# A change to a kernel

A Trainium2 kernel in raw Bass. Each change is traced through the code before it is run; then its result is given, and at the end why.

## The inputs

From the reference program:

~~~python
kernel_name = 'mk_xattn_ffn_d2_seqx_r8_79aa1a'
~~~

The reference program's inputs, by name, type and shape:

~~~text
x: float32 [32, 128, 128]
ctx_1024: float32 [32, 128, 128]
mask_Bx1xSxS2_ik0: int32 [32, 1, 128, 128]
L0_xattn_Wqkv: float32 [384, 128]
L0_xattn_Wout: float32 [128, 128]
L0_xattn_b_out: float32 [128]
L0_xattn_Wgate: float32 [128, 128]
L0_xattn_b_gate: float32 [128]
L0_xattn_gamma: float32 [128]
L0_xattn_beta: float32 [128]
L0_ffn_wqkv: float32 [2, 128, 1536]
L0_ffn_q_scale: float32 [2, 64]
L0_ffn_k_scale: float32 [2, 64]
L0_ffn_wo: float32 [2, 512, 128]
L0_ffn_ln_g: float32 [2, 128]
L0_ffn_ln_b: float32 [2, 128]
L0_ffn_w1: float32 [2, 128, 682]
L0_ffn_b1: float32 [2, 682]
L0_ffn_w2: float32 [2, 341, 128]
L0_ffn_b2: float32 [2, 128]
L1_xattn_Wq: float32 [128, 128]
L1_xattn_bq: float32 [128]
L1_xattn_Wk: float32 [128, 128]
L1_xattn_bk: float32 [128]
L1_xattn_Wv: float32 [128, 128]
L1_xattn_bv: float32 [128]
L1_xattn_Wo: float32 [128, 128]
L1_xattn_bo: float32 [128]
L1_ffn_gate_w: float32 [128, 8]
L1_ffn_gate_b: float32 [8]
L1_ffn_sw1: float32 [128, 128]
L1_ffn_sb1: float32 [128]
L1_ffn_sw2: float32 [128, 128]
L1_ffn_sb2: float32 [128]
L1_ffn_w1: float32 [8, 128, 128]
L1_ffn_b1: float32 [8, 128]
L1_ffn_w2: float32 [8, 128, 128]
L1_ffn_b2: float32 [8, 128]
~~~

## The kernel

This version passes the check below. Parts that the changes do not touch are left out, as marked.

~~~python
from contextlib import ExitStack
import concourse.bass as bass
import numpy as np
from concourse import mybir
F32 = mybir.dt.float32
BF16 = mybir.dt.bfloat16
I32 = mybir.dt.int32
U32 = mybir.dt.uint32
ALU = mybir.AluOpType
ACT = mybir.ActivationFunctionType
AX = mybir.AxisListType
P = 128
NSEQ = 32
PAIRS = NSEQ // 2
GROUP = 4
STEPS = NSEQ // GROUP // 2
NH, ND = 16, 8
WH, WD = 8, 64
# ... lines 19 to 25 left out
CF = {}
# ... lines 27 to 32 left out
CB = {}
# ... lines 34 to 40 left out
class Chain:
    def __init__(self, eng, sem, step, per_step):
        self.eng, self.sem, self.base, self.per_step, self.n = eng, sem, step * per_step, per_step, 0
    def tag(self, ins):
        ins.then_inc(self.sem, 1)
        self.n += 1
    def wait(self):
        self.eng.wait_ge(self.sem, self.base + self.n)
    def end(self):
        assert self.n == self.per_step, (self.n, self.per_step)
def slot_head(slot):
    return 8 * (slot // 8) + 2 * (slot % 4) + slot % 8 // 4
def within(p, count):
    return not isinstance(p, int) or 0 <= p < count
def wait_of(eng, sem, p, per_step, k):
    if not isinstance(p, int) or p >= 0:
        eng.wait_ge(sem, p * per_step + k)
def run_steps(eng, step, count, ahead, behind):
    for it in range(-ahead, behind):
# ... lines 60 to 62 left out
    for it in range(count - ahead, count + behind):
        step(it)
def narrow_stage(nc, g, first):
    tag = "n1_" if first else "n2_"
    with ExitStack() as ctx:
        def sb(name, shape, dt):
            return ctx.enter_context(nc.sbuf_tensor(tag + name, shape, dt))
        def ps(name, shape, dt):
            return ctx.enter_context(nc.psum_tensor(tag + name, shape, dt))
# ... lines 72 to 75 left out
        x_all, z_all, ctx_all, cf, cb = g["x"], g["z"], g["ctx"], g["cf"], g["cb"]
        xn_all = z_all
        ident, identb = cf[:, CF["ident"]], cb[:, CB["ident"]]
# ... lines 79 to 88 left out
        z_in = [sb(f"z_in{u}", [P, 2, P], F32) for u in range(2)]
        xT = [sb(f"xT{u}", [P, 2, P], F32) for u in range(2)]
# ... lines 91 to 95 left out
        qT = [sb(f"qT{u}", [P, NH // 2, P], BF16) for u in range(2)]
        kT = [sb(f"kT{u}", [P, NH // 2, P], BF16) for u in range(2)]
        v_next = [sb(f"v_next{u}", [P, P], F32) for u in range(2)]
        vaug = [sb(f"vaug{u}", [P, NH, 32], F32) for u in range(2)]
        negmax = [sb(f"negmax{u}", [P, NH], F32) for u in range(2)]
        negrest = [sb(f"negrest{u}", [P, NH], F32) for u in range(2)]
        shift = [sb(f"shift{u}", [P, 2, NH], BF16) for u in range(2)]
        shiftT = [sb(f"shiftT{u}", [2 * NH, P], BF16) for u in range(2)]
        prob = [sb(f"prob{u}", [P, NH, P], F32) for u in range(2)]
        oT = [sb(f"oT{u}", [P, 4, P], F32) for u in range(2)]
        rsum = [sb(f"rsum{u}", [P, NH], F32) for u in range(2)]
        att = [sb(f"att{u}", [P, P], F32) for u in range(2)]
        attT = [sb(f"attT{u}", [P, P], F32) for u in range(2)]
        aoT = [sb(f"aoT{u}", [P, P], F32) for u in range(2)]
        gate = [sb(f"gate{u}", [P, P], F32) for u in range(2)]
# ... lines 111 to 116 left out
        front = [ps(f"front{u}", [P, 512], F32) for u in range(2)]
        tile = [ps(f"tile{u}", [P, 1024], F32) for u in range(2)]
        obank = [ps(f"obank{u}", [P, 512], F32) for u in range(2)]
        stats_ready, rstd_ready = sem("stats_ready"), sem("rstd_ready")
        z_ready, ctx_ready = sem("z_ready"), sem("ctx_ready")
        zT_ready, xT_ready, qkv_ready, v_ready = sem("zT_ready"), sem("xT_ready"), sem("qkv_ready"), sem("v_ready")
        rot_ready, split_ready, vaug_ready = sem("rot_ready"), sem("split_ready"), sem("vaug_ready")
        stackT_ready, qT_ready, kT_ready = sem("stackT_ready"), sem("qT_ready"), sem("kT_ready")
        scores_ready, max_done = sem("scores_ready"), sem("max_done")
        shift_ready, shiftT_psum, shiftT_ready = sem("shift_ready"), sem("shiftT_psum"), sem("shiftT_ready")
        shifted_ready, exp_done, pv_ready = sem("shifted_ready"), sem("exp_done"), sem("pv_ready")
        oT_ready, o_ready, att_ready = sem("oT_ready"), sem("o_ready"), sem("att_ready")
        attT_psum, attT_ready, ao_ready, aoT_ready = sem("attT_psum"), sem("attT_ready"), sem("ao_ready"), sem("aoT_ready")
        gate_psum, gate_ready, x_done = sem("gate_psum"), sem("gate_ready"), sem("x_done")
        ones_set = sem("ones_set")
        dve_norm, dve_rot, dve_shift, dve_out = sem("dve_norm"), sem("dve_rot"), sem("dve_shift"), sem("dve_out")
# ... lines 133 to 141 left out
        def _(dve):
# ... lines 143 to 165 left out
            def norm_again(p, ch):
# ... lines 167 to 170 left out
                wait_of(dve, zT_ready, p - 1, 2, 2)
                for u in range(2):
                    dve.tensor_scalar(z_in[u][:, 1, :], ctx_all[:, 2 * p + u, :], mv[:, u, 1, 0:1],
                                      rstd[:, 2 * u + 1:2 * u + 2], ALU.subtract,
                                      ALU.mult).then_inc(ctx_ready, 1)
# ... lines 176 to 185 left out
            def normed(p):
                dve.wait_ge(rstd_ready, p * NORMS + NORMS)
                wait_of(dve, zT_ready, p - 1, 2, 2)
                source = xn_all if first else x_all
                for u in range(2):
                    dve.tensor_scalar(z_in[u][:, 0, :], source[:, 2 * p + u, :], mv[:, u, 0, 0:1],
                                      rstd[:, 2 * u:2 * u + 1], ALU.subtract, ALU.mult).then_inc(z_ready, 1)
            def rotate(p, u, ch):
                if first and isinstance(p, int) and p == 0:
# ... lines 195 to 197 left out
                qk = front[u][:, 0:2 * P]
                if first:
# ... lines 200 to 203 left out
                        cf[:, CF["rope_s"]].rearrange("p (h t r) -> p h t r", t=2, r=4), ALU.mult))
                    ch.wait()
                    dve.tensor_tensor(rot[u][:, :], rot[u][:, :], rot_b[u][:, :], ALU.add).then_inc(rot_ready, 1)
                else:
                    ch.tag(dve.tensor_tensor(rot[u][:, :], qk, g["row_n2"][:, 0:2 * P], ALU.add))
                    ch.wait()
# ... lines 210 to 234 stand in the diff
                ch.tag(dve.reciprocal(rsum[u][:, :], o[:, :, ND]))
                ch.wait()
# ... lines 237 to 242 stand in the diff
                    if first:
                        xn = xn_all[:, 2 * p + u, :]
                        dve.wait_ge(gate_ready, p * 2 + u + 1)
                        ch.tag(dve.tensor_tensor(with_out[u][:, :], obank[u][:, 256:384], g["row_n1"][:, 0:P],
                                                 ALU.add))
                        ch.wait()
                        ch.tag(dve.tensor_tensor(mix[u][:, 0, :], with_out[u][:, :], xn, ALU.subtract))
                        ch.wait()
                        ch.tag(dve.scalar_tensor_tensor(out=mix[u][:, 1, :], in0=gate[u][:, :], scalar=1.0,
# ... lines 252 to 257 left out
                    else:
                        dve.wait_ge(ao_ready, p * 2 + u + 1)
                        ch.tag(dve.tensor_tensor(mix[u][:, 0, :], obank[u][:, P:2 * P], g["row_n2"][:, 3 * P:4 * P],
# ... lines 261 to 263 left out
            def z_norm_stats(p):
                ch = Chain(dve, dve_z, p, 1)
                dve.wait_ge(x_done, p * 2 + 2)
                settle(dve, g["passed"])
                for u in range(2):
                    last = dve.bn_stats(z_stats[:, u, :], x_all[:, 2 * p + u, :])
                ch.tag(last)
                ch.wait()
                settle(dve, g["passed"])
                for u in range(2):
                    last = dve.bn_aggr(z_mv[:, u, :], z_stats[:, u, :])
                last.then_inc(z_stats_ready, 1)
                ch.end()
            def z_normed(p):
                dve.wait_ge(z_rstd_ready, p + 1)
                for u in range(2):
                    dve.tensor_scalar(z_all[:, 2 * p + u, :], x_all[:, 2 * p + u, :], z_mv[:, u, 0:1],
                                      z_rstd[:, u:u + 1], ALU.subtract, ALU.mult)
            def step(it):
                norm, project, attend, after = it + 2, it + 1, it, it - 1
# ... lines 284 to 319 stand in the diff
            run_steps(dve, step, PAIRS, 2, 2)
        @block.gpsimd
        def _(pool):
            if first:
                pool.memset(g["ones_row"][:, :], 1.0).then_inc(g["set_up"], 1)
                pool.memset(g["minus_half"][:, :], -0.5).then_inc(g["set_up"], 1)
# ... lines 326 to 337 left out
            def inverse_deviation(p, n, ch):
                pool.wait_ge(stats_ready, p * NORMS + n + 1)
                settle(pool, g["passed"])
                of = slice(0, 2 if first else 1)
# ... lines 342 to 345 left out
            def split(p, u, ch):
                wait_of(pool, stackT_ready, p - 1, 2, u + 1)
# ... lines 348 to 381 left out
            def step(it):
                norm, project = it + 2, it + 1
                if within(it, PAIRS):
                    for u in range(2):
                        pool.wait_ge(v_ready, it * 2 + u + 1)
                        wait_of(pool, pv_ready, it - 1, 2, u + 1)
                        settle(pool, g["passed"])
                        by_head = lambda ap: ap.rearrange("p (h r) -> p h r", r=ND)
                        if first:
# ... lines 391 to 394 left out
                if within(norm, PAIRS):
                    ch_norm = Chain(pool, pool_norm, norm, NORMS)
                    inverse_deviation(norm, 0, ch_norm)
                if within(project, PAIRS):
                    ch_split = Chain(pool, pool_split, project, 8)
                    split(project, 0, ch_split)
                if within(norm, PAIRS) and first:
                    inverse_deviation(norm, 1, ch_norm)
                if within(project, PAIRS):
                    split(project, 1, ch_split)
                    ch_split.end()
                if within(it - 1, PAIRS):
                    z_inverse_deviation(it - 1)
                if within(norm, PAIRS):
                    ch_norm.end()
            run_steps(pool, step, PAIRS, 2, 1)
        @block.scalar
        def _(act):
            if first:
                act.wait_ge(g["tables_loaded"], g["tables_count"])
            def take_values(p, u):
# ... lines 416 to 471 stand in the diff
            if first:
                pe.wait_ge(g["tables_loaded"], g["tables_count"])
                pe.wait_ge(g["set_up"], 3)
            def stack_pair(u, h):
                rows = slice(SLOT * (h % 2), SLOT * (h % 2) + SLOT)
# ... lines 477 to 483 stand in the diff
                        last = pe.transpose(into[:, pair * P:(pair + 1) * P],
                                            stack[u][:, which, 2 * pair:2 * pair + 2, :]
                                            .rearrange("p h s -> p (h s)"), identb)
                last.then_inc(stackT_ready, 1)
            def transpose_inputs(p, u):
                pe.wait_ge(z_ready, p * 2 + u + 1)
                pe.wait_ge(ctx_ready, p * 2 + u + 1)
                wait_of(pe, rot_ready, p - 1, 2, u + 1)
                pe.transpose(front[u][:, 0:P], z_in[u][:, 0, :], ident)
                pe.transpose(front[u][:, P:2 * P], z_in[u][:, 1, :], ident).then_inc(zT_ready, 1)
            def project_inputs(p, u):
                pe.wait_ge(xT_ready, p * 2 + u + 1)
                for which, at in ((0, 0), (1, P), (1, 2 * P)):
                    last = pe.matmul(front[u][:, at:at + P], xT[u][:, which, :], wqkv[:, at:at + P], start=True,
                                     stop=True)
                last.then_inc(qkv_ready, 1)
            def scores(p, u, c):
                if c == 0:
# ... lines 502 to 508 stand in the diff
                                  heads(g["neg_mask"][:, 2 * p + u, :]), start=True, stop=False,
                                  skip_group_check=True)
                for j in range(8):
                    slot = 4 * (j % 2) + j // 2
                    q, k = stack_pair(u, slot_head(8 * c + slot))
                    last = pe.matmul(tile[u][:, P * slot:P * (slot + 1)], q, k, start=first, stop=True,
                                     skip_group_check=True)
                last.then_inc(scores_ready, 1)
            def shifted_scores(p, u, c):
# ... lines 518 to 524 stand in the diff
                        for t in range(3):
                            pe.matmul(bank, identb, heads(bias3[:, t, :]), start=(t == 0), stop=False,
                                      skip_group_check=True)
                    else:
                        pe.matmul(bank, identb, heads(g["neg_maskT"][:, 2 * p + u, :]), start=True, stop=False,
                                  skip_group_check=True)
                for j in range(8):
                    slot = 4 * (j % 2) + j // 2
                    q, k = stack_pair(u, slot_head(8 * c + slot))
                    pe.matmul(tile[u][:, P * slot:P * (slot + 1)], k, q, start=False, stop=False,
                              skip_group_check=True)
                for slot in range(8):
                    last = pe.matmul(tile[u][:, P * slot:P * (slot + 1)], pick[:, 8 * c + slot, :],
                                     shiftT[u][:, :], start=False, stop=True, skip_group_check=True)
                last.then_inc(shifted_ready, 1)
            def values(p, u, c):
                if c == 0:
# ... lines 542 to 548 stand in the diff
                    last = pe.matmul(obank[u][row:row + 32, P * (h // 4):P * (h // 4) + P], vaug[u][:, h, :],
                                     prob[u][:, slot, :], start=True, stop=True)
                return last
            def turn_back(p, u):
                pe.wait_ge(oT_ready, p * 2 + u + 1)
                for n in range(4):
                    last = pe.transpose(obank[u][:, n * P:(n + 1) * P], oT[u][:, n, :], ident)
                last.then_inc(o_ready, 1)
            def transpose_attended(p, u):
                pe.wait_ge(att_ready, p * 2 + u + 1)
                pe.transpose(obank[u][:, 0:P], att[u][:, :], ident).then_inc(attT_psum, 1)
            def project_attended(p, u):
                pe.wait_ge(attT_ready, p * 2 + u + 1)
                if first:
                    pe.matmul(obank[u][:, 2 * P:3 * P], attT[u][:, :], wout, start=True, stop=True)
                    pe.matmul(obank[u][:, P:2 * P], wout, attT[u][:, :], start=True,
                              stop=True).then_inc(ao_ready, 1)
                else:
                    pe.matmul(obank[u][:, P:2 * P], attT[u][:, :], wout, start=True,
                              stop=True).then_inc(ao_ready, 1)
            def project_gate(p, u):
                pe.wait_ge(aoT_ready, p * 2 + u + 1)
                pe.matmul(obank[u][:, 384:512], g["ones_row"][0:1, :], g["row_n1"][0:1, P:2 * P], start=True,
# ... lines 572 to 622 stand in the diff
def mask_stage(nc, g):
    N = 2 * GROUP
    with ExitStack() as ctx:
        row_max = ctx.enter_context(nc.sbuf_tensor("mk_row_max", [P, NSEQ], F32))
        mask = ctx.enter_context(nc.sbuf_tensor("mk_mask", [P, NSEQ, P], I32))
        turned = [ctx.enter_context(nc.psum_tensor(f"mk_turned{k}", [P, 512], F32)) for k in range(NSEQ // N)]
# ... lines 629 to 640 left out
        def _(dve):
# ... lines 642 to 645 left out
            for k, seqs in enumerate(parts):
                dve.wait_ge(neg_mask_ready, k + 1)
                dve.tensor_reduce(row_max[:, seqs], g["neg_mask"][:, seqs, :], AX.X, ALU.max).then_inc(
                    row_max_ready, 1)
            dve.wait_ge(row_max_ready, NSEQ // N)
            dve.tensor_scalar(g["q_scale"][:, :, 0], row_max[:, :], 0.0, float(ND) ** -0.5, ALU.is_equal, ALU.mult)
# ... lines 652 to 677 left out
def wide_stage(nc, g, layer, s, glu):
    with ExitStack() as ctx:
        def sb(name, shape, dt):
            return ctx.enter_context(nc.sbuf_tensor("w_" + name, shape, dt))
        def ps(name, shape, dt):
            return ctx.enter_context(nc.psum_tensor("w_" + name, shape, dt))
        z_all, cf, cb = g["z"], g["cf"], g["cb"]
        ident, identb = cf[:, CF["ident"]], cb[:, CB["ident"]]
# ... lines 686 to 702 left out
        negmax = [sb(f"negmax{u}", [P, WH], F32) for u in range(2)]
        prob = [sb(f"prob{u}", [P, WH, P], F32) for u in range(2)]
# ... lines 705 to 707 left out
        attT = [sb(f"attT{u}", [P, 4, P], F32) for u in range(2)]
# ... lines 709 to 711 left out
        obank = ps("obank", [P, 512], F32)
        block = ctx.enter_context(nc.Block())
        n0 = layer * PAIRS
        def wait(eng, name, p, per_step, k):
            if not isinstance(p, int) or p >= 0:
                eng.wait_ge(s[name], (n0 + p) * per_step + k)
# ... lines 718 to 724 left out
        def _(dve):
# ... lines 726 to 758 left out
            def row_max(p, u):
                wait(dve, "scores_ready", p, 2, u + 1)
                dve.tensor_reduce(negmax[u][:, :], tile[u][:, :].rearrange("p (h k) -> p h k", h=WH), AX.X,
                                  ALU.max, negate=True).then_inc(s["max_ready"], 1)
            def divide(p, u):
                for half in range(2):
                    slots = slice(4 * half, 4 * half + 4)
                    wait(dve, "exp_done", p, 4, 2 * u + half + 1)
                    dve.reciprocal(inv_sum[u][:, slots], row_sum[u][:, slots]).then_inc(s["inv_sum_ready"], 1)
                    wait(dve, "inv_sum_ready", p, 4, 2 * u + half + 1)
                    dve.tensor_tensor(prob[u][:, slots, :], prob[u][:, slots, :],
                                      inv_sum[u][:, slots].unsqueeze(2).broadcast_to([P, 4, P]),
                                      ALU.mult).then_inc(s["prob_ready"], 1)
# ... lines 772 to 775 left out
            def add_to_z(p, u):
                wait(dve, "out_ready", p, 2, u + 1)
                zb = z_all[:, 2 * p + u, :]
                dve.tensor_tensor(zb, zb, obank[:, 0:P], ALU.add).then_inc(s["z_done"], 1)
            def step(it):
                project, after = it + 1, it - 1
                is_now, is_next, is_last = within(it, PAIRS), within(project, PAIRS), within(after, PAIRS)
# ... lines 783 to 811 left out
        def _(pool):
# ... lines 813 to 824 left out
            def take_values(p, u):
                wait(pool, "v_ready", p, 2, u + 1)
                wait(pool, "pv_ready", p - 1, 2, u + 1)
                settle(pool, g["passed"])
                pool.tensor_scalar(value[u][:, :, :].rearrange("p h r -> p (h r)"), v_next[u][:, :], 1.0, 0.0,
                                   ALU.mult, ALU.add).then_inc(s["v_taken"], 1)
# ... lines 831 to 837 left out
            def step(it):
# ... lines 839 to 841 left out
                is_now, is_next = within(it, PAIRS), within(project, PAIRS)
# ... lines 843 to 857 left out
        def _(act):
            act.wait_ge(s["edge_ready"], 2 * layer + 2)
            settle(act, g["passed"])
            def copy_z(p, u):
                act.activation(zc[u][:, :], z_all[:, 2 * p + u, :], ACT.Copy).then_inc(s["zc_ready"], 1)
            def shift_tokens(p, u):
                wait(act, "zT_ready", p, 1, 1)
                at = P * u
                act.activation(hT[u][0:WD, :], v_bank[0:WD, at:at + P], ACT.Copy)
                act.activation(hT[u][WD:P, 1:P], v_bank[WD:P, at:at + P - 1], ACT.Copy).then_inc(s["hT_ready"], 1)
            def take_qk(p, u):
                wait(act, "qk_ready", p, 2, u + 1)
                wait(act, "rot_ready", p - 1, 2, u + 1)
                act.activation(raw[u][:, :], qk_bank[:, :], ACT.Copy).then_inc(s["raw_ready"], 1)
                act.activation(square[u][:, :], qk_bank[:, :], ACT.Square).then_inc(s["square_ready"], 1)
            def take_v(p, u):
                wait(act, "v_psum", p, 2, u + 1)
                wait(act, "v_taken", p - 1, 2, u + 1)
                act.activation(v_next[u][:, :], v_bank[:, :], ACT.Copy).then_inc(s["v_ready"], 1)
            def take_qkT(p, u):
                wait(act, "qkT_psum", p, 2, u + 1)
                act.activation(qkT[u][:, :, :].rearrange("p h k -> p (h k)"), tile[u][:, :],
                               ACT.Copy).then_inc(s["qkT_ready"], 1)
            def exponentials(p, u, half):
                wait(act, "max_ready", p, 2, u + 1)
                for slot in range(4 * half, 4 * half + 4):
                    last = act.activation(prob[u][:, slot, :], tile[u][:, slot * P:(slot + 1) * P], ACT.Exp,
                                          bias=negmax[u][:, slot:slot + 1], accum_out=row_sum[u][:, slot:slot + 1])
                last.then_inc(s["exp_done"], 1)
            def take_second_probT(p):
                wait(act, "probT_psum", p, 2, 2)
                act.activation(probT[1][:, :, :].rearrange("p h q -> p (h q)"), tile[1][:, :], ACT.Copy).then_inc(
                    s["second_probT_ready"], 1)
            def take_attT(p, u):
                wait(act, "pv_ready", p, 2, u + 1)
                act.activation(attT[u][:, :, :].rearrange("p c q -> p (c q)"), obank[:, :],
                               ACT.Copy).then_inc(s["attT_ready"], 1)
            def step(it):
                project, after = it + 1, it - 1
                is_now, is_next, is_last = within(it, PAIRS), within(project, PAIRS), within(after, PAIRS)
# ... lines 898 to 930 left out
        def _(pe):
# ... lines 932 to 934 left out
            def transpose_z(p):
# ... lines 936 to 939 left out
                last.then_inc(s["zT_ready"], 1)
# ... lines 941 to 959 left out
            def scores(p, u):
                wait(pe, "qkT_ready", p, 2, u + 1)
                for half in range(2):
                    bank = tile[u][:, 512 * half:512 * half + 512]
                    pe.matmul(bank, identb, band.unsqueeze(1).broadcast_to([P, 4, P]), start=True, stop=False,
                              skip_group_check=True)
                for j in range(8):
                    slot = 4 * (j % 2) + j // 2
                    h = slot_head(slot)
                    rows = slice(WD * (h % 2), WD * (h % 2) + WD)
                    last = pe.matmul(tile[u][:, P * slot:P * (slot + 1)], qkT[u][rows, h // 2, :],
                                     qkT[u][rows, WH // 2 + h // 2, :], start=False, stop=True,
                                     skip_group_check=True)
                last.then_inc(s["scores_ready"], 1)
# ... lines 974 to 979 left out
            def times_values(p, u):
# ... lines 981 to 990 left out
                last.then_inc(s["pv_ready"], 1)
            def project_attended(p, u):
                wait(pe, "attT_ready", p, 2, u + 1)
                for c in range(4):
                    last = pe.matmul(obank[:, 0:P], attT[u][:, c, :], wo[:, c, :], start=(c == 0), stop=(c == 3))
                last.then_inc(s["out_ready"], 1)
            def step(it):
                project, after = it + 1, it - 1
                is_now, is_next, is_last = within(it, PAIRS), within(project, PAIRS), within(after, PAIRS)
# ... lines 1000 to 1044 left out
    sp.dma_start(g["before"][1:P, seqs, :], g["z"][0:P - 1, seqs, WD:P]).then_inc(sem, 16)
def glu_stage(nc, g, layer, s, wide):
    with ExitStack() as ctx:
        def sb(name, shape, dt):
            return ctx.enter_context(nc.sbuf_tensor("m_" + name, shape, dt))
        def ps(name, shape, dt):
            return ctx.enter_context(nc.psum_tensor("m_" + name, shape, dt))
        z_all, cf = g["z"], g["cf"]
        ident = cf[:, CF["ident"]]
        N = GROUP * P
        LAST = CHUNKS[2][1]
        w1, w2, b1, ln, before = g["glu_w1"], g["glu_w2"], g["glu_b1"], g["glu_ln"], g["before"]
# ... lines 1057 to 1065 left out
        gate = [ps(f"gate{i}", [P, N], F32) for i in range(2)]
# ... lines 1067 to 1070 left out
        def wait(eng, name, p, per_step, k):
            if not isinstance(p, int) or p >= 0:
                eng.wait_ge(s[name], (n0 + p) * per_step + k)
# ... lines 1074 to 1081 left out
        def _(dve):
# ... lines 1083 to 1130 left out
            def step(it):
                norm, after = it + 1, it - 1
                is_now, is_next, is_last = within(it, STEPS), within(norm, STEPS), within(after, STEPS)
# ... lines 1134 to 1178 left out
        def _(act):
            act.wait_ge(s["b1_loaded"], 96 * layer + 96)
            settle(act, g["passed"])
            def step(it):
                for i in range(6):
                    c, rows = i % 3, CHUNKS[i % 3][1]
                    wait(act, "gate_ready", it, 6, i + 1)
                    chunk_before(act, "gated_ready", it, i)
                    act.activation(gel[i % 2][0:rows, :], gate[i % 2][0:rows, :], ACT.Gelu,
                                   bias=b1[0:rows, 1, c:c + 1]).then_inc(s["gel_ready"], 1)
# ... lines 1189 to 1192 left out
        def _(pe):
# ... lines 1194 to 1199 left out
            def project_chunk(p, i):
# ... lines 1201 to 1205 left out
                pe.matmul(gate[i % 2][0:rows, :], w1[:, HID + at:HID + at + rows], hT[u][:, :], start=True,
                          stop=True).then_inc(s["gate_ready"], 1)
# ... lines 1208 to 1221 left out
            def step(it):
                norm, after = it + 1, it - 1
                is_now, is_next, is_last = within(it, STEPS), within(norm, STEPS), within(after, STEPS)
# ... lines 1225 to 1240 left out
def expert_stage(nc, g, out):
    with ExitStack() as ctx:
        def sb(name, shape, dt):
            return ctx.enter_context(nc.sbuf_tensor("x_" + name, shape, dt))
        def ps(name, shape, dt):
            return ctx.enter_context(nc.psum_tensor("x_" + name, shape, dt))
        def sem(name):
            return ctx.enter_context(nc.semaphore("x_" + name))
        x_all, z_all, cf = g["x"], g["z"], g["cf"]
        ident, iota = cf[:, CF["ident"]], cf[:, CF["iota"]]
        N = GROUP * P
        E, ALL = EXPERTS, EXPERTS + 1
        TILES = NSEQ // GROUP
        HALF = NSEQ // 2
# ... lines 1255 to 1263 left out
        prob = [sb(f"prob{k}", [P, HALF, E], F32) for k in range(2)]
# ... lines 1265 to 1276 left out
        turn_ready, zT_ready, logits_ready, logits_read = (sem("turn_ready"), sem("zT_ready"), sem("logits_ready"),
# ... lines 1278 to 1285 left out
        def _(dve):
            ch = Chain(dve, routed, 0, 20)
            for half in range(2):
# ... lines 1289 to 1297 left out
                dve.tensor_tensor(less[half][:, :, :], logits[half][:, :, :], each(top[half][:, :]),
                                  ALU.subtract).then_inc(less_ready, 1)
# ... lines 1300 to 1325 left out
                dve.tensor_tensor(weight[:, HALF * half:HALF * (half + 1), 0:E], picked[half][:, :, :],
                                  prob[half][:, :, :], ALU.mult).then_inc(weight_ready, 1)
# ... lines 1328 to 1357 left out
        def _(act):
            for half in range(2):
                for i in range(TILES // 2 * half, TILES // 2 * (half + 1)):
                    act.wait_ge(turn_ready, i + 1)
                    act.activation(zT_all[:, GROUP * i:GROUP * (i + 1), :].rearrange("p n t -> p (n t)"),
                                   turn[i % 2][:, :], ACT.Copy).then_inc(zT_ready, 1)
            for half in range(2):
                act.wait_ge(less_ready, half + 1)
                act.activation(raised[half][:, :, :], less[half][:, :, :], ACT.Exp).then_inc(raised_ready, 1)
# ... lines 1367 to 1371 left out
            with act.Fori(0, TILES) as t:
                for e in range(ALL):
                    act.wait_ge(hid_ready, t * ALL + e + 1)
                    act.activation(hg[e % 3][:, :], hid[e % 3][:, :], ACT.Gelu,
                                   bias=b1[:, e:e + 1]).then_inc(hg_ready, 1)
# ... lines 1377 to 1432 left out
def program(nc, d, out):
    with ExitStack() as ctx:
        def sb(name, shape, dt=F32):
            return ctx.enter_context(nc.sbuf_tensor(name, shape, dt))
        def sem(name):
            return ctx.enter_context(nc.semaphore(name))
# ... lines 1439 to 1506 left out
def constants():
# ... lines 1508 to 1522 left out
    scale = base[None, :] ** ((t - P // 2) / f(32))[:, None]
# ... lines 1524 to 1564 left out
~~~

## The check

Each version is built for the chip and then run in the instruction-level simulator with its race detector on. The run must end, and the outputs must be finite and agree with the reference within bounds. A version can fail by a data race, a semaphore race, a deadlock, NaN or inf, wrong values, a read of memory that it has not written, or a refusal by the build. The simulator fills memory that was never written with NaN and refuses most reads of bytes that still belong to an earlier tile. The race detector takes semaphore waits and drains, with what follows from them, as order. Queue order serves between TensorE's matmuls and transposes, except in the row-tile case below; on another engine it does not order a compute instruction's write after an earlier compute instruction's read, whatever the distance. It also counts as data races, when nothing orders them, two engines on one PSUM bank and 32-partition quadrant, reads included; two matmuls from different row tiles of one tiling mode into one bank and quadrant; and two Pool instructions in which different Q7 cores both read or both write the same 16 partitions, the cores being counted from each operand's start partition. A wait on an engine's compute instruction covers its earlier compute instructions. Most reads of SBUF or PSUM bytes last written under another tensor's name are refused, padding included.

## Change 1, to the kernel above

~~~diff
--- before.py
+++ after.py
@@ -210,25 +210,18 @@
                     dve.tensor_scalar(rot[u][:, 0:P], rot[u][:, 0:P], g["q_scale"][:, 2 * p + u, :], None,
                                       ALU.mult).then_inc(rot_ready, 1)
             def row_max(p, c, u):
-                dve.wait_ge(scores_ready, p * 4 + 2 * c + u + 1)
+                dve.wait_ge(scores_ready, p * 4 + 2 * u + c + 1)
                 dve.tensor_reduce(negmax[u][:, 8 * c:8 * c + 8], tile[u][:, :].rearrange("p (h k) -> p h k", h=8),
                                   AX.X, ALU.max, negate=True).then_inc(max_done, 1)
-            def shifts(p):
-                ch = Chain(dve, dve_shift, p, 4)
-                dve.wait_ge(max_done, p * 4 + 4)
-                for u in range(2):
-                    ch.tag(dve.tensor_copy(shift[u][:, 0, :], negmax[u][:, :]))
-                ch.wait()
-                for u in range(2):
-                    ch.tag(dve.tensor_tensor(negrest[u][:, :], negmax[u][:, :], shift[u][:, 0, :], ALU.subtract))
-                ch.wait()
-                for u in range(2):
-                    dve.tensor_copy(shift[u][:, 1, :], negrest[u][:, :]).then_inc(shift_ready, 1)
-                for u in range(2):
-                    dve.wait_ge(shiftT_psum, p * 2 + u + 1)
-                    dve.tensor_copy(shiftT[u][:, :],
-                                    tile[u][0:2 * NH, 0:64].bitcast(BF16)).then_inc(shiftT_ready, 1)
-                ch.end()
+            def shifts(p, u, ch):
+                dve.wait_ge(max_done, p * 4 + 2 * u + 2)
+                ch.tag(dve.tensor_copy(shift[u][:, 0, :], negmax[u][:, :]))
+                ch.wait()
+                ch.tag(dve.tensor_tensor(negrest[u][:, :], negmax[u][:, :], shift[u][:, 0, :], ALU.subtract))
+                ch.wait()
+                dve.tensor_copy(shift[u][:, 1, :], negrest[u][:, :]).then_inc(shift_ready, 1)
+                dve.wait_ge(shiftT_psum, p * 2 + u + 1)
+                dve.tensor_copy(shiftT[u][:, :], tile[u][0:2 * NH, 0:64].bitcast(BF16)).then_inc(shiftT_ready, 1)
             def divide(p, u, ch):
                 dve.wait_ge(o_ready, p * 2 + u + 1)
                 o = obank[u][:, :].rearrange("p (h r) -> p h r", r=32)
@@ -237,6 +230,10 @@
                 dve.tensor_tensor(att[u][:, :].rearrange("p (h r) -> p h r", r=ND), o[:, :, 0:ND],
                                   rsum[u][:, :].unsqueeze(2).broadcast_to([P, NH, ND]),
                                   ALU.mult).then_inc(att_ready, 1)
+            def take_qT(p, u):
+                dve.wait_ge(stackT_ready, p * 2 + u + 1)
+                dve.tensor_copy(qT[u][:, :, :].rearrange("p h q -> p (h q)"),
+                                tile[u][:, 0:512].bitcast(BF16)).then_inc(qT_ready, 1)
             def add_to_x(p, ch):
                 for u in range(2):
                     xb = x_all[:, 2 * p + u, :]
@@ -284,36 +281,41 @@
                 if within(norm, PAIRS):
                     ch_norm = Chain(dve, dve_norm, norm, 4 if first else 3)
                     norm_stats(norm, ch_norm)
-                if within(attend, PAIRS):
-                    for u in range(2):
-                        dve.wait_ge(stackT_ready, attend * 2 + u + 1)
-                        dve.tensor_copy(qT[u][:, :, :].rearrange("p h q -> p (h q)"),
-                                        tile[u][:, 0:512].bitcast(BF16)).then_inc(qT_ready, 1)
-                if within(after, PAIRS):
+                is_now, is_next, is_last = within(attend, PAIRS), within(project, PAIRS), within(after, PAIRS)
+                if is_now:
+                    ch_shift = Chain(dve, dve_shift, attend, 4)
+                    take_qT(attend, 0)
+                if is_last:
                     ch_out = Chain(dve, dve_out, after, 10 if first else 4)
-                for u in range(2):
-                    if within(attend, PAIRS):
-                        row_max(attend, 0, u)
-                    if within(after, PAIRS):
-                        divide(after, u, ch_out)
-                if within(project, PAIRS):
+                    divide(after, 0, ch_out)
+                if is_now:
+                    row_max(attend, 0, 0)
+                    take_qT(attend, 1)
+                    row_max(attend, 1, 0)
+                    shifts(attend, 0, ch_shift)
+                if is_last:
+                    divide(after, 1, ch_out)
+                if is_now:
+                    row_max(attend, 0, 1)
+                if is_next:
                     ch_rot = Chain(dve, dve_rot, project, 4 if first else 2)
                     rotate(project, 0, ch_rot)
-                if within(attend, PAIRS):
-                    for u in range(2):
-                        row_max(attend, 1, u)
-                    shifts(attend)
-                if within(project, PAIRS):
+                if is_now:
+                    row_max(attend, 1, 1)
+                    shifts(attend, 1, ch_shift)
+                    ch_shift.end()
+                if is_last:
+                    add_to_x(after, ch_out)
+                    ch_out.end()
+                if is_next:
                     rotate(project, 1, ch_rot)
                     ch_rot.end()
                 if within(it - 2, PAIRS):
                     z_normed(it - 2)
+                if is_last:
+                    z_norm_stats(after)
                 if within(norm, PAIRS) and first:
                     norm_again(norm, ch_norm)
-                if within(after, PAIRS):
-                    add_to_x(after, ch_out)
-                    ch_out.end()
-                    z_norm_stats(after)
                 if within(norm, PAIRS):
                     normed(norm)
                     ch_norm.end()
@@ -416,56 +418,76 @@
                 act.wait_ge(qkv_ready, p * 2 + u + 1)
                 wait_of(act, vaug_ready, p - 1, 2, u + 1)
                 act.activation(v_next[u][:, :], front[u][:, 2 * P:3 * P], ACT.Copy).then_inc(v_ready, 1)
+            def take_kT(p, u):
+                act.wait_ge(stackT_ready, p * 2 + u + 1)
+                act.activation(kT[u][:, :, :].rearrange("p h k -> p (h k)"), tile[u][:, 512:1024].bitcast(BF16),
+                               ACT.Copy).then_inc(kT_ready, 1)
+            def take_inputs(p, u):
+                act.wait_ge(zT_ready, p * 2 + u + 1)
+                zT = front[u][:, 0:2 * P]
+                out = xT[u][:, :, :].rearrange("p s t -> p (s t)")
+                if first:
+                    act.activation(out, zT, ACT.Identity, scale=g["cols"][:, 0:1],
+                                   bias=g["cols"][:, 1:2]).then_inc(xT_ready, 1)
+                else:
+                    act.activation(out, zT, ACT.Copy).then_inc(xT_ready, 1)
+            def copy_context(p):
+                wait_of(act, zT_ready, p - 1, 2, 2)
+                for u in range(2):
+                    act.activation(z_in[u][:, 1, :], ctx_all[:, 2 * p + u, :], ACT.Copy).then_inc(ctx_ready, 1)
+            def take_attT(p, u):
+                act.wait_ge(attT_psum, p * 2 + u + 1)
+                act.activation(attT[u][:, :], obank[u][:, 0:P], ACT.Copy).then_inc(attT_ready, 1)
+            def take_aoT(p, u):
+                act.wait_ge(ao_ready, p * 2 + u + 1)
+                act.activation(aoT[u][:, :], obank[u][:, P:2 * P], ACT.Identity,
+                               bias=g["cols"][:, 2:3]).then_inc(aoT_ready, 1)
+            def half_tanh(p, u):
+                act.wait_ge(gate_psum, p * 2 + u + 1)
+                act.activation(gate[u][:, :], obank[u][:, 384:512], ACT.Tanh, scale=0.5).then_inc(gate_ready, 1)
+            def exponentials(p, u, c):
+                act.wait_ge(shifted_ready, p * 4 + 2 * u + c + 1)
+                act.activation(prob[u][:, 8 * c:8 * c + 8, :].rearrange("p h q -> p (h q)"), tile[u][:, :],
+                               ACT.Exp).then_inc(exp_done, 1)
+            def take_oT(p, u):
+                act.wait_ge(pv_ready, p * 2 + u + 1)
+                act.activation(oT[u][:, :, :].rearrange("p g q -> p (g q)"), obank[u][:, :],
+                               ACT.Copy).then_inc(oT_ready, 1)
             def step(it):
                 norm, project, after = it + 2, it + 1, it - 1
-                if within(it, PAIRS):
-                    for u in range(2):
-                        act.wait_ge(stackT_ready, it * 2 + u + 1)
-                        act.activation(kT[u][:, :, :].rearrange("p h k -> p (h k)"),
-                                       tile[u][:, 512:1024].bitcast(BF16), ACT.Copy).then_inc(kT_ready, 1)
-                if within(project, PAIRS):
-                    for u in range(2):
-                        act.wait_ge(zT_ready, project * 2 + u + 1)
-                        zT = front[u][:, 0:2 * P]
-                        out = xT[u][:, :, :].rearrange("p s t -> p (s t)")
-                        if first:
-                            act.activation(out, zT, ACT.Identity, scale=g["cols"][:, 0:1],
-                                           bias=g["cols"][:, 1:2]).then_inc(xT_ready, 1)
-                        else:
-                            act.activation(out, zT, ACT.Copy).then_inc(xT_ready, 1)
+                is_now, is_next, is_last = within(it, PAIRS), within(project, PAIRS), within(after, PAIRS)
+                if is_now:
+                    take_kT(it, 0)
+                if is_next:
+                    take_inputs(project, 0)
+                    take_inputs(project, 1)
+                if is_now:
+                    take_kT(it, 1)
+                if is_next:
                     take_values(project, 0)
-                    if first:
-                        take_values(project, 1)
+                if is_last:
+                    take_attT(after, 0)
                 if within(norm, PAIRS) and not first:
-                    wait_of(act, zT_ready, norm - 1, 2, 2)
-                    for u in range(2):
-                        act.activation(z_in[u][:, 1, :], ctx_all[:, 2 * norm + u, :], ACT.Copy).then_inc(ctx_ready, 1)
-                if within(after, PAIRS):
-                    for u in range(2):
-                        act.wait_ge(attT_psum, after * 2 + u + 1)
-                        act.activation(attT[u][:, :], obank[u][:, 0:P], ACT.Copy).then_inc(attT_ready, 1)
-                if within(project, PAIRS) and not first:
+                    copy_context(norm)
+                if is_last and first:
+                    take_aoT(after, 0)
+                if is_last:
+                    take_attT(after, 1)
+                if is_now:
+                    exponentials(it, 0, 0)
+                if is_last and first:
+                    take_aoT(after, 1)
+                if is_next:
                     take_values(project, 1)
-                if within(after, PAIRS):
-                    if first:
-                        for u in range(2):
-                            act.wait_ge(ao_ready, after * 2 + u + 1)
-                            act.activation(aoT[u][:, :], obank[u][:, P:2 * P], ACT.Identity,
-                                           bias=g["cols"][:, 2:3]).then_inc(aoT_ready, 1)
-                        for u in range(2):
-                            act.wait_ge(gate_psum, after * 2 + u + 1)
-                            act.activation(gate[u][:, :], obank[u][:, 384:512], ACT.Tanh,
-                                           scale=0.5).then_inc(gate_ready, 1)
-                if within(it, PAIRS):
-                    for c in range(2):
-                        for u in range(2):
-                            act.wait_ge(shifted_ready, it * 4 + 2 * c + u + 1)
-                            act.activation(prob[u][:, 8 * c:8 * c + 8, :].rearrange("p h q -> p (h q)"),
-                                           tile[u][:, :], ACT.Exp).then_inc(exp_done, 1)
-                    for u in range(2):
-                        act.wait_ge(pv_ready, it * 2 + u + 1)
-                        act.activation(oT[u][:, :, :].rearrange("p g q -> p (g q)"), obank[u][:, :],
-                                       ACT.Copy).then_inc(oT_ready, 1)
+                if is_last and first:
+                    half_tanh(after, 0)
+                    half_tanh(after, 1)
+                if is_now:
+                    exponentials(it, 0, 1)
+                    exponentials(it, 1, 0)
+                    take_oT(it, 0)
+                    exponentials(it, 1, 1)
+                    take_oT(it, 1)
             run_steps(act, step, PAIRS, 2, 1)
         @block.tensor
         def _(pe):
@@ -477,7 +499,7 @@
                 return qT[u][rows, h // 2, :], kT[u][rows, h // 2, :]
             def transpose_stack(p, u):
                 pe.wait_ge(split_ready, p * 2 + u + 1)
-                wait_of(pe, exp_done, p - 1, 4, 2 + u + 1)
+                wait_of(pe, exp_done, p - 1, 4, 2 * u + 2)
                 for which in range(2):
                     into = tile[u][:, 512 * which:512 * which + 512].bitcast(BF16)
                     for pair in range(NH // 2):
@@ -502,7 +524,7 @@
                     pe.wait_ge(qT_ready, p * 2 + u + 1)
                     pe.wait_ge(kT_ready, p * 2 + u + 1)
                 else:
-                    pe.wait_ge(max_done, p * 4 + u + 1)
+                    pe.wait_ge(max_done, p * 4 + 2 * u + 1)
                 for half in range(2):
                     if not first:
                         pe.matmul(tile[u][:, 512 * half:512 * half + 512], identb,
@@ -518,7 +540,7 @@
                 if c == 0:
                     pe.wait_ge(shiftT_ready, p * 2 + u + 1)
                 else:
-                    pe.wait_ge(exp_done, p * 4 + u + 1)
+                    pe.wait_ge(exp_done, p * 4 + 2 * u + 1)
                 for half in range(2):
                     bank = tile[u][:, 512 * half:512 * half + 512]
                     if first:
@@ -542,7 +564,7 @@
                     pe.wait_ge(vaug_ready, p * 2 + u + 1)
                     wait_of(pe, x_done, p - 1, 2, u + 1)
                 else:
-                    pe.wait_ge(exp_done, p * 4 + 2 + u + 1)
+                    pe.wait_ge(exp_done, p * 4 + 2 * u + 2)
                 for h in range(8 * c, 8 * c + 8):
                     row = 32 * (h % 4)
                     slot = 8 * c + 4 * (h % 2) + h % 8 // 2
@@ -572,51 +594,56 @@
                           stop=False)
                 pe.matmul(obank[u][:, 384:512], aoT[u][:, :], w[:, 4 * P:5 * P], start=False,
                           stop=True).then_inc(gate_psum, 1)
+            def transpose_shifts(p, u):
+                pe.wait_ge(shift_ready, p * 2 + u + 1)
+                pe.transpose(tile[u][0:2 * NH, 0:64].bitcast(BF16),
+                             shift[u][:, :, :].rearrange("p t h -> p (t h)"), identb).then_inc(shiftT_psum, 1)
             def step(it):
                 project, after = it + 1, it - 1
                 is_now, is_next, is_last = within(it, PAIRS), within(project, PAIRS), within(after, PAIRS)
                 if is_now:
-                    for u in range(2):
-                        transpose_stack(it, u)
-                if is_next:
-                    for u in range(2):
-                        transpose_inputs(project, u)
-                for u in range(2):
-                    if is_last:
-                        turn_back(after, u)
-                    if is_now:
-                        scores(it, u, 0)
+                    transpose_stack(it, 0)
+                if is_next:
+                    transpose_inputs(project, 0)
+                    transpose_inputs(project, 1)
+                if is_last:
+                    turn_back(after, 0)
+                if is_now:
+                    scores(it, 0, 0)
+                    transpose_stack(it, 1)
+                if is_last:
+                    turn_back(after, 1)
+                    transpose_attended(after, 0)
+                if is_now:
+                    scores(it, 0, 1)
+                    scores(it, 1, 0)
                 if is_next:
                     project_inputs(project, 0)
-                if is_now:
-                    scores(it, 0, 1)
-                if is_next and first:
+                if is_last:
+                    project_attended(after, 0)
+                if is_now:
+                    transpose_shifts(it, 0)
+                    shifted_scores(it, 0, 0)
+                if is_last:
+                    transpose_attended(after, 1)
+                if is_now:
+                    scores(it, 1, 1)
+                if is_last:
+                    project_attended(after, 1)
+                if is_next:
                     project_inputs(project, 1)
-                if is_now:
-                    scores(it, 1, 1)
-                if is_last:
-                    for u in range(2):
-                        transpose_attended(after, u)
-                if is_next and not first:
-                    project_inputs(project, 1)
-                if is_last:
-                    for u in range(2):
-                        project_attended(after, u)
                 if is_last and first:
-                    for u in range(2):
-                        project_gate(after, u)
-                if is_now:
-                    for u in range(2):
-                        pe.wait_ge(shift_ready, it * 2 + u + 1)
-                        pe.transpose(tile[u][0:2 * NH, 0:64].bitcast(BF16),
-                                     shift[u][:, :, :].rearrange("p t h -> p (t h)"), identb).then_inc(shiftT_psum, 1)
-                    for u in range(2):
-                        shifted_scores(it, u, 0)
-                    for u in range(2):
-                        shifted_scores(it, u, 1)
-                        values(it, u, 0)
-                    for u in range(2):
-                        values(it, u, 1).then_inc(pv_ready, 1)
+                    project_gate(after, 0)
+                    project_gate(after, 1)
+                if is_now:
+                    shifted_scores(it, 0, 1)
+                    values(it, 0, 0)
+                    transpose_shifts(it, 1)
+                    shifted_scores(it, 1, 0)
+                    values(it, 0, 1).then_inc(pv_ready, 1)
+                    shifted_scores(it, 1, 1)
+                    values(it, 1, 0)
+                    values(it, 1, 1).then_inc(pv_ready, 1)
             run_steps(pe, step, PAIRS, 2, 1)
     nc.clear_and_free_semaphores(used)
     nc.all_engine_barrier()
~~~

### Trace

1. The hunks in order.
 - DVE helpers: `row_max` now waits `scores_ready` at `p * 4 + 2 * u + c + 1`. `shifts` becomes per sequence `u`, waiting `max_done` at `p * 4 + 2 * u + 2`, and takes its chain from outside. It touches `negmax`, `shift`, `negrest`, `shiftT` and `tile[u]`.
 - DVE `take_qT`: the old inline copy from `tile[u][:, 0:512]`, as a helper.
 - DVE `step`: the work for u=0 and u=1 is interleaved; `add_to_x` sits after `shifts(attend, 1, ch_shift)`.
 - ACT: copies become helpers and `step` is reordered; `exponentials` waits `shifted_ready` at `2 * u + c + 1`.
 - PE waits: `transpose_stack` and `values` (c=1) wait `exp_done` at `2 * u + 2`; `scores` (c=1) waits `max_done` at `2 * u + 1`; `shifted_scores` (c=1) waits `exp_done` at `2 * u + 1`.
 - PE `step`: reordered, with `transpose_shifts` as a helper.

2. Does every renumbered count match its new producer order? PE issues scores as (u,c) = (0,0), (0,1), (1,0), (1,1), so `scores_ready` in pair 0 reads 1, 2, 3, 4, which is 2u+c+1. DVE issues `row_max(attend, 0, 0)`, `row_max(attend, 1, 0)`, `row_max(attend, 0, 1)`, `row_max(attend, 1, 1)`; the arguments are (p, c, u), so `max_done` has the same order. `shifted_scores` and `exponentials` both go (0,0), (0,1), (1,0), (1,1). For pair 15 the bases are 60 and the last values 64. All the counts agree.

3. Does `dve_shift` still balance? The chain is made with 4 per step. Each `shifts` call tags the first `tensor_copy` and the `tensor_tensor`, so two calls give 4 tags, and `ch_shift.end()` comes after both. The waits inside are at base+1, +2, +3, +4, on one engine. Balanced.

4. Does `values` with c=0 still have its `prob` half? It has no `exp_done` wait of its own for c=0. `shifted_scores(it, 0, 1)` waits `exp_done` at 4p+1 just before `values(it, 0, 0)` on PE, and `shifted_scores(it, 1, 1)` waits 4p+3 before `values(it, 1, 0)`. The Trainium skill states that matmuls start and complete in program order, and that the engine instruction queues hold their order. The read is covered.

5. Is `tile[u]` shared safely? `scores(it, u, 0)` waits `qT_ready` and `kT_ready`, which cover the two readers of the transposed stack. `scores(it, u, 1)` waits the first row maximum. `transpose_shifts(it, u)` waits `shift_ready`, issued after both maxima. `shifted_scores(it, u, 0)` waits `shiftT_ready`, and the c=1 round waits the first exponential. The next pair's `transpose_stack` waits the second exponential. Each hand-over is closed by a semaphore.

6. `front[u]`: `transpose_inputs` waits `rot_ready` for the previous pair, and `project_inputs` waits `xT_ready`. Ordering between `rotate` and the `take_values` read of the same bank would depend on lines 195 to 197, which are left out; the diff does not alter them. No finding is drawn there.

7. The engines now run in a new order, so the waits have to be walked together. At it=0 there is no `after` pair. PE passes `transpose_stack(0, 0)`, the input transposes, `scores(0, 0, 0)`, `transpose_stack(0, 1)`, `scores(0, 0, 1)` and `scores(0, 1, 0)`. DVE passes `take_qT(0, 0)`, a maximum, `take_qT(0, 1)`, a maximum, then `shifts(0, 0, ...)` waiting `shiftT_psum` 1. PE reaches `transpose_shifts(0, 0)` after `project_inputs(1, 0)`, which needs only ACT's `take_inputs`. DVE then goes through the u=1 maxima to `shifts(0, 1, ...)`, waiting `shiftT_psum` 2. PE reaches `values(0, 0, 0)`, where `wait_of(pe, x_done, p - 1, 2, u + 1)` has p-1 = -1 and emits no wait, so `transpose_shifts(0, 1)` issues and the step ends.

8. At it=1 `after` is 0. DVE: `take_qT(1, 0)`, `divide(0, 0)`, `row_max` c=0 u=0, `take_qT(1, 1)`, `row_max` c=1 u=0, `shifts(1, 0)`. PE supplies each in turn: `turn_back(0, 0)`, `scores(1, 0, 0)`, `transpose_stack(1, 1)`, `turn_back(0, 1)`, `transpose_attended(0, 0)`, `scores(1, 0, 1)`, `scores(1, 1, 0)`, `project_inputs(2, 0)`, `project_attended(0, 0)`, `transpose_shifts(1, 0)`. ACT has `take_attT(0, 0)` before its exponentials, so the middle of the step advances. DVE goes on with `divide(0, 1)`, the u=1 maximum, `rotate(2, 0)`, the last maximum, and `shifts(1, 1)`.

9. What does `shifts(1, 1)` need? It executes `dve.wait_ge(shiftT_psum, p * 2 + u + 1)`, which is 1*2+1+1 = 4. The increment to 4 is on `transpose_shifts(it, 1)`. On PE that call stands after `values(it, 0, 0)`:
 `shifted_scores(it, 0, 1)`, `values(it, 0, 0)`, `transpose_shifts(it, 1)`.

10. What does `values(1, 0, 0)` need? Its c=0 branch runs `wait_of(pe, x_done, p - 1, 2, u + 1)`, so x_done must be at least 0*2+0+1 = 1. `x_done` marks the residual update of pair 0, and `z_norm_stats` waits it at `p * 2 + 2` right after `add_to_x` to read `x_all`. The printed body of `add_to_x` forms `mix` from `obank[u]`; its closing lines, including the increment itself, are left out, but the update of `x_all` can only follow those DVE instructions. Nothing earlier in step 1 or in step 0 calls `add_to_x(0, ...)`, because `is_last` first holds at it=1.

11. Where is `add_to_x(0, ...)` on DVE? The added lines read `shifts(attend, 1, ch_shift)`, `ch_shift.end()`, then `if is_last:` `add_to_x(after, ch_out)`. So DVE waits at `shiftT_psum` >= 4 before it can issue the update that raises `x_done`. PE waits at `x_done` >= 1 before it can issue the transpose that raises `shiftT_psum` to 4. Could another engine free either? ACT produces neither semaphore, and Pool's printed step has no residual update. In the old order both shift transposes preceded every `values` call, so no such ring existed.

12. Does the second narrow stage matter? The same two orders hold there, but the first stage already meets the ring at it=1. Legality of the helpers closes quickly: their operands, engines and memories are those of the removed inline code, and no new buffers appear.

13. Weighing: the counts, the chain and the bank hand-overs close, and step 0 runs through. At it=1 PE holds in `values(1, 0, 0)` on `x_done`, and DVE holds in `shifts(1, 1)` on `shiftT_psum`, each behind the other's in-order queue. This depends on no timing and comes before any output. The forecast is a deadlock.

Verdict before the run: it deadlocks (chance of passing: 3 in 100).

### Result

The version deadlocked.

~~~text
DeadlockException: Deadlock detected!
simulate(): machine quiescent with 53 timeline(s) still parked — deadlock:
  core 0 I-1175: parked on SemWait { wait: SyncWait { sync_type: semaphore, id: 179, ant_name: Some("n1_shifted_ready"), wait_mode: sem_ge_reg, wait_value: None, wait_reg: Some("Activation_tmp_1172") }, receive_overhead_ns: 8 }
  core 0 I-1713: parked on SemWait { wait: SyncWait { sync_type: semaphore, id: 191, ant_name: Some("n1_x_done"), wait_mode: sem_ge_reg, wait_value: None, wait_reg: Some("PE_tmp_1561") }, receive_overhead_ns: 29 }
[cut]
~~~

## Trying a fix

Steps 9 to 11 found it: n1_x_done is the PE wait in values(1, 0, 0), and Activation's n1_shifted_ready wait is the consequence. The cut message hides DVE. Moving transpose_shifts(it, 1) ahead restores the old precedence and leaves DVE's new order alone.

~~~diff
--- before.py
+++ after.py
@@ -638,6 +638,6 @@
                 if is_now:
                     shifted_scores(it, 0, 1)
+                    transpose_shifts(it, 1)
                     values(it, 0, 0)
-                    transpose_shifts(it, 1)
                     shifted_scores(it, 1, 0)
                     values(it, 0, 1).then_inc(pv_ready, 1)
~~~

The transpose now needs only shift_ready, which DVE raises before waiting on shiftT_psum. DVE can then finish shifts(1, 1), run add_to_x(0, ...) and release values(1, 0, 0). Counts and operands stay unchanged, and values(it, 0, 0) still follows the exp_done wait. The remaining risk is a race in left-out lines, such as those in rotate, that the deadlock hid; the printed hand-overs make that unlikely. Chance of passing: 88 in 100.

The patched version passed the check.

The run confirms that the patch cures the ring in both narrow stages, in the simulator, not on a chip. "Needs only `shift_ready`" is false: the transpose still stands behind `shifted_scores(it, 0, 1)` and its `exp_done` wait. Given up: `values(it, 0, 0)` can no longer issue before `shift_ready` for u=1. Moving `add_to_x` ahead of `shifts(attend, 1, ch_shift)` would also break the ring; no run tested it.

## Why change 1 failed

The rule, from the code, is that a wait must not stand on its engine ahead of an increment that the wait's own producer needs first. Before the change, both shift transposes preceded every `values` call of the step. A chip would hang too (not run): the Trainium skill's page on debugging hangs names an unsatisfiable set of semaphore waits as a cause.

The trace in hindsight. The forecast was right, and steps 9 to 11 decided it with the true pair of waits.

Step 4 is false in "the engine instruction queues hold their order": the Trainium skill's TensorE page gives PE a partial reorder window that pulls LDWEIGHTS ahead, and only matmuls keep program order. Its conclusion on `prob` stands through the `exp_done` wait.

Step 10 is false in "right after `add_to_x`": in the new step `rotate(project, 1, ch_rot)` and `z_normed(it - 2)` can stand between it and `z_norm_stats`.

Step 10 also inferred the `x_done` increment from left-out lines; the park on that semaphore and the passing run support it. Step 6 left `front[u]` open. The deadlock settles nothing there, but the patched version passes the check with those lines unchanged.

To carry over. When a change reorders waits or increments on any engine, list for each wait the call that raises it and what that call's engine waits on first. Walk the first trip where previous-pair waits such as `x_done` are really emitted, since it=0 skips them.
